# A change to a kernel

A Trainium2 kernel in raw Bass. Each change is traced through the code before it is run; then its result is given, and at the end why.

## The inputs

From the reference program:

~~~python
kernel_name = 'mk_recurrent_d1_jaxref_r8_6d21a3'
_drawn_inputs = setup_inputs
def setup_inputs(seed: int=0):
    np.random.seed(seed)
    _w = jnp.asarray
    def _L0_attn_setup():
        import math
        import jax, jax.numpy as jnp
        import numpy as np
        D_MODEL = 128
        N_HEADS = 16
        D_K = D_MODEL // N_HEADS
        THETA = 10000.0
        def _rope(t, cos, sin):
            B, H, S, d = t.shape
            tp = t.reshape(B, H, S, d // 2, 2)
            even, odd = (tp[..., 0], tp[..., 1])
            r_even = even * cos - odd * sin
            r_odd = even * sin + odd * cos
            return jnp.stack([r_even, r_odd], axis=-1).reshape(B, H, S, d)
        key = jax.random.key(seed)
        k1, k2, k3 = jax.random.split(key, 3)
        B, S = (2, 256)
        x = jax.random.normal(k1, (B, S, D_MODEL), dtype=jnp.float32)
        std_qkv = math.sqrt(2.0 / (D_MODEL + 3 * D_MODEL))
        std_out = math.sqrt(2.0 / (D_MODEL + D_MODEL))
        w_qkv = jnp.clip(jax.random.normal(k2, (3 * D_MODEL, D_MODEL), dtype=jnp.float32) * std_qkv, -3 * std_qkv, 3 * std_qkv)
        b_qkv = jnp.zeros((3 * D_MODEL,), dtype=jnp.float32)
        w_out = jnp.clip(jax.random.normal(k3, (D_MODEL, D_MODEL), dtype=jnp.float32) * std_out, -3 * std_out, 3 * std_out)
        b_out = jnp.zeros((D_MODEL,), dtype=jnp.float32)
        return {'x': x, 'w_qkv': w_qkv, 'b_qkv': b_qkv, 'w_out': w_out, 'b_out': b_out}
    _L0_attn_in = _L0_attn_setup()
    def _L0_ffn_setup():
        import jax, jax.numpy as jnp
        import numpy as np
        EPS = 1e-05
        def _quantize(W):
            gamma = jnp.mean(jnp.abs(W))
            return jnp.clip(jnp.round(W / (gamma + EPS)), -1.0, 1.0)
        key = jax.random.key(seed)
        k_x, k_w1, k_b1, k_w2, k_b2 = jax.random.split(key, 5)
        n_embd = 128
        d_ff = 4 * n_embd
        B, S = (4, 512)
        bound1 = 1.0 / np.sqrt(n_embd)
        bound2 = 1.0 / np.sqrt(d_ff)
        x = jax.random.normal(k_x, (B, S, n_embd), dtype=jnp.float32)
        W1 = jax.random.uniform(k_w1, (d_ff, n_embd), jnp.float32, -bound1, bound1)
        b1 = jax.random.uniform(k_b1, (d_ff,), jnp.float32, -bound1, bound1)
        W2 = jax.random.uniform(k_w2, (n_embd, d_ff), jnp.float32, -bound2, bound2)
        b2 = jax.random.uniform(k_b2, (n_embd,), jnp.float32, -bound2, bound2)
        return {'x': x, 'W1': W1, 'b1': b1, 'W2': W2, 'b2': b2}
    _L0_ffn_in = _L0_ffn_setup()
    _d = {'L0_attn_x': _L0_attn_in['x'], 'L0_attn_w_qkv': _L0_attn_in['w_qkv'], 'L0_attn_b_qkv': _L0_attn_in['b_qkv'], 'L0_attn_w_out': _L0_attn_in['w_out'], 'L0_attn_b_out': _L0_attn_in['b_out'], 'L0_ffn_W1': _L0_ffn_in['W1'], 'L0_ffn_b1': _L0_ffn_in['b1'], 'L0_ffn_W2': _L0_ffn_in['W2'], 'L0_ffn_b2': _L0_ffn_in['b2']}
    _x0 = _d['L0_attn_x']
    _d['L0_attn_x'] = jax.random.normal(jax.random.fold_in(jax.random.key(seed), 1), (16, 256, 128), dtype=_x0.dtype)
    del _x0
    return _d
def setup_inputs(seed=0):
    import zlib
    import numpy as np
    out = dict(_drawn_inputs(seed))
    spreads = {'L0_attn_b_qkv': (0.0, 0.1), 'L0_attn_b_out': (0.0, 0.1)}
    factors = {'L0_ffn_b1': 8.0, 'L0_ffn_b2': 200.0}
    for name, (base, spread) in spreads.items():
        noise = np.random.default_rng([zlib.crc32(name.encode()), seed]).standard_normal(out[name].shape)
        drawn = base * np.exp(spread * noise) if base else spread * noise
        out[name] = jnp.asarray(drawn.astype(out[name].dtype))
    for name, factor in factors.items():
        out[name] = (out[name] * factor).astype(out[name].dtype)
    return out
~~~

## The kernel

This version passes the check below. Parts that the changes do not touch are left out, as marked.

~~~python
from contextlib import ExitStack
import concourse.bass as bass
from concourse import mybir
F32 = mybir.dt.float32
BF16 = mybir.dt.bfloat16
F16 = mybir.dt.float16
ALU = mybir.AluOpType
ACT = mybir.ActivationFunctionType
AX_X = mybir.AxisListType.X
P = 128
DK = 8
QUAD = 32
LN_EPS = 1e-5
Q_EPS = 1e-5
SUM_EPS = 1e-8
Z_MIN = -87.0
MASKED = -1e30
PARTS = 3
ROWS = DK * PARTS * PARTS
SHIFT_ROWS = ROWS + PARTS
AHEAD = 4
STEPS = 12
PASS1 = 15
PASS2 = 31
def attention_ffn_gate(nc, x, w_qkv_t, b_qkv_all, w_out_t, b_out_col, w1_t, w1_rows, b1_cols,
                       w2_t, w2_rows, b2_col, ident_in, mask_in, rope_in, out):
    B, S, D = x.shape
    T = S // P
    H = D // DK
    F = w1_t.shape[1]
    FB = F // P
    G = H // 4
    SCALE = float(DK) ** -0.5
    NT = B * T
    HEADW = DK + 1
    assert T == 2 and D == P and G == 4 and FB == 4 and 3 * G == STEPS
    UNITS = [(g, kb, qb) for g in range(G) for kb, qb in ((0, 0), (0, 1), (1, 1))]
    NU = len(UNITS)
    with ExitStack() as ctx:
        def sb(name, shape, dt=F32):
            return ctx.enter_context(nc.sbuf_tensor(name, shape, dt))
        def sem(name):
            return ctx.enter_context(nc.semaphore(name))
# ... lines 44 to 47 left out
        rope = sb("rope", [P, T, 4 * DK])
# ... lines 49 to 56 left out
        w2n = sb("w2n", [P, F])
        b1 = sb("b1", [P, FB])
        b2 = sb("b2", [P, 1])
        wabs = sb("wabs", [P, 2])
        gam = sb("gam", [P, 2])
        thr = sb("thr", [P, 2, 2])
        lowq = sb("lowq", [P, 2, F])
        w1q = sb("w1q", [P, F], F16)
        w2q = sb("w2q", [P, FB, D])
# ... lines 66 to 74 left out
        qk = sb("qk", [P, T, 2 * D])
        vaug = sb("vaug", [P, AHEAD, T, H, HEADW])
        rot_a = sb("rot_a", [P, T, 2 * D])
        rot_b = sb("rot_b", [P, T, 2 * D])
        rot = sb("rot", [P, T, 2 * D])
        rem = sb("rem", [P, T, 2 * D])
        parts = sb("parts", [P, PARTS, T, 2, D], BF16)
        partsT = sb("partsT", [P, 2, PARTS, S], BF16)
        qstack = sb("qstack", [P, AHEAD, H, S], BF16)
        kstack = sb("kstack", [P, AHEAD, H, S], BF16)
        mx = sb("mx", [P, 3, H])
        mrem = sb("mrem", [P, T, H])
        mparts = sb("mparts", [P, T, P // H, H], BF16)
        mT = sb("mT", [PARTS * H, S], BF16)
# ... lines 89 to 92 left out
        onorm = sb("onorm", [P, T, D])
        onT = sb("onT", [P, S])
        hT = sb("hT", [P, FB, S])
        zc = sb("zc", [P, S])
        e_z = sb("e_z", [P, S])
        den = sb("den", [P, S])
        sig = sb("sig", [P, S])
        gT = sb("gT", [P, AHEAD, S])
        sg = sb("sg", [P, S])
        res = sb("res", [P, 2, T, D])
        s1 = ctx.enter_context(nc.psum_tensor("s1", [P, 2, 512], F32))
        s2 = ctx.enter_context(nc.psum_tensor("s2", [P, 2, 512], F32))
        pv = ctx.enter_context(nc.psum_tensor("pv", [P, 2, 512], F32))
        misc = ctx.enter_context(nc.psum_tensor("misc", [P, 2, 512], F32))
# ... lines 107 to 118 left out
        weights_ready = sem("weights_ready")
# ... lines 120 to 129 left out
        qk_ready = sem("qk_ready")
        v_ready = sem("v_ready")
        v_ones = sem("v_ones")
        mmax_ready = sem("mmax_ready")
        rope_terms = sem("rope_terms")
        rotated = sem("rotated")
# ... lines 136 to 140 left out
        partsT_ready = sem("partsT_ready")
        s1_ps = sem("s1_ps")
        max_ready = sem("max_ready")
        shift_step = sem("shift_step")
        mT_ps = sem("mT_ps")
        mT_ready = sem("mT_ready")
# ... lines 147 to 154 left out
        onorm_ready = sem("onorm_ready")
        onT_ps = sem("onT_ps")
        onT_ready = sem("onT_ready")
        h_ps = sem("h_ps")
        h_ready = sem("h_ready")
        z_ps = sem("z_ps")
        zc_ready = sem("zc_ready")
        e_ready = sem("e_ready")
        silu_step = sem("silu_step")
        g_ready = sem("g_ready")
        s_ps = sem("s_ps")
        sg_ready = sem("sg_ready")
        sgT_ps = sem("sgT_ps")
        res_ready = sem("res_ready")
        JOBS = [
            (0, "xnT", [(xnT_ready, 1, 1), (xnT_hi_ready, 1, 1)]),
            (48, "onT", [(onT_ready, 1, 1)]),
            (1, "qkv0", [(qk_ready, 2, 1), (v_ready, 2, 1)]),
            (49, "proj", [(sg_ready, 1, 1)]),
            (2, "qkv1", [(qk_ready, 2, 2), (v_ready, 2, 2)]),
            (26, "h0", [(h_ready, FB, 2)]),
            (27, "h1", [(h_ready, FB, 4)]),
            (51, "back", [(res_ready, 1, 1)]),
            (28, "shift", [(mT_ready, 1, 1)]),
            (30, "z", [(g_ready, 1, 1)]),
            (9, "partsq", [(partsT_ready, 2, 1)]),
            (9, "partsk", [(partsT_ready, 2, 2)]),
            (46, "o0", [(onorm_ready, 1, 1)]),
            (46, "o1", [(onorm_ready, 1, 1)]),
        ]
        assert all(a[0] % STEPS <= b[0] % STEPS for a, b in zip(JOBS, JOBS[1:]))
        BANK = {name: n % 2 for n, (_, name, _) in enumerate(JOBS)}
        assert (BANK["o0"], BANK["o1"]) == (0, 1)
        NJ = len(JOBS)
        def at_step(table, step, t, known):
            for row in table:
                lag = row[0] // STEPS
                if row[0] % STEPS == step and 0 <= known - lag < B:
                    yield t - lag, known - lag, row
        def iterations(eng, body):
            for t in range(AHEAD):
                body(t, t)
            with eng.Fori(AHEAD, B - AHEAD + 1, AHEAD) as t0:
                for j in range(AHEAD):
                    body(t0 + j, AHEAD + j)
            for t in range(B, B + AHEAD):
                body(t, t)
        FIRST_PASS = [(PASS1 + u, u) for u in range(NU)]
        SECOND_PASS = [(PASS2 + u, u) for u in range(NU)]
        scratch = nc.dram_tensor("scratch", [2, 2, PARTS, D, S], BF16, kind="Internal").ap()
        block = ctx.enter_context(nc.Block())
        @block.sync
        def _(sp):
            half = NT // 2
            xt = x.rearrange("b (i p) d -> p (b i) d", p=P)
            sp.dma_start(xs[:, 0:half, :], xt[:, 0:half, :]).then_inc(x_loaded[0], 16)
            for dst, src in ((ident, ident_in), (mask, mask_in), (rope, rope_in)):
                sp.dma_start(dst[:], src).then_inc(consts_loaded, 16)
            for dst, src in ((wqkv, w_qkv_t), (bqkv, b_qkv_all), (wout, w_out_t), (bout, b_out_col),
                             (w1, w1_t), (w1n, w1_rows), (w2, w2_t), (w2n, w2_rows), (b1, b1_cols),
                             (b2, b2_col)):
                sp.dma_start(dst[:], src).then_inc(weights_loaded, 16)
            sp.dma_start(xs[:, half:NT, :], xt[:, half:NT, :]).then_inc(x_loaded[1], 16)
            sp.wait_ge(stack_ones, 1)
            def spread(b, kb, side):
                sp.wait_ge(partsT_ready, 2 * b + side + 1)
                sp.dma_start(scratch[kb % 2, side].rearrange("c p s -> p c s"), partsT[:, side, :, :]
                             ).then_inc(spread_out[side], 16)
            def stack(b, kb, side):
                sp.wait_ge(spread_out[side], 16 * (b + 1))
                if side == 0:
                    src = scratch[kb % 2, 0].rearrange("c (d h) s -> (c d) (h s)", d=DK)
                    sp.dma_start(qstack[0:ROWS, kb % AHEAD, :, :].rearrange("p h s -> p (h s)"),
                                 src.unsqueeze(1).broadcast_to([PARTS * DK, PARTS, H * S])
                                 ).then_inc(stacks_loaded[kb % 2], 16)
                    return
                for n in range(PARTS):
                    rows = slice(DK * PARTS * n, DK * PARTS * (n + 1))
                    sp.dma_start(kstack[rows, kb % AHEAD, :, :].rearrange("p h s -> p (h s)"),
                                 scratch[kb % 2, 1].rearrange("c (d h) s -> d c (h s)", d=DK)
                                 ).then_inc(stacks_loaded[kb % 2], 16)
            def shift(b, kb):
                sp.wait_ge(mT_ready, b + 1)
                for c in range(PARTS):
                    sp.dma_start(qstack[ROWS + c:ROWS + c + 1, kb % AHEAD, :, :],
                                 mT[H * c:H * (c + 1), :]).then_inc(shifts_loaded, 16)
            def store(b, kb):
                sp.wait_ge(res_ready, b + 1)
                sp.dma_start(out[bass.ds(b, 1), :, :].rearrange("o (i p) d -> p (o i) d", p=P),
                             res[:, kb % 2, :, :]).then_inc(stored[kb % 2], 16)
            WORK = [(28, shift), (52, store), (9, spread, 0), (9, spread, 1), (10, stack, 0), (10, stack, 1)]
            def iteration(t, known):
                for step in range(STEPS):
                    for b, kb, (_, what, *args) in at_step(WORK, step, t, known):
                        what(b, kb, *args)
            iterations(sp, iteration)
            for s in stored:
                sp.wait_ge(s, 16 * B // 2)
        @block.tensor
        def _(pe):
            pe.wait_ge(abs_ready, 3)
            nc.tensor.matmul(misc[:, 0, 0:2], ones[:, :], wabs[:, :], start=True, stop=True).then_inc(gamma_sum, 1)
            pe.wait_ge(weights_ready, 2)
            pe.wait_ge(consts_ready, 2)
            pe.wait_ge(pv_zeroed, 1)
            pe.wait_ge(weights_loaded, 160)
            def job_bank(n, t, known):
                for back in range(2, 4 * NJ, 2):
                    m, it = (n - back) % NJ, (n - back) // NJ
                    lag = JOBS[m][0] // STEPS
                    if 0 <= known + it - lag < B:
                        for s, per, at in JOBS[m][2]:
                            pe.wait_ge(s, per * (t + it - lag) + at)
                        return
            def job(n, t, known, name, b, kb):
# ... lines 270 to 306 left out
                    mm.then_inc(h_ps, 1)
                elif name == "z":
                    pe.wait_ge(h_ready, FB * b + FB)
                    for f in range(FB):
                        mm = nc.tensor.matmul(bank[:, 0:S], w2q[:, f, :], hT[:, f, :], start=f == 0, stop=f == FB - 1)
                    mm.then_inc(z_ps, 1)
                elif name in ("o0", "o1"):
                    i = int(name[-1])
                    pe.wait_ge(oT_ready, G * b + G)
# ... lines 316 to 326 left out
                elif name == "back":
                    pe.wait_ge(sg_ready, b + 1)
                    for i in range(T):
                        mm = nc.tensor.transpose(bank[:, P * i:P * (i + 1)], sg[:, P * i:P * (i + 1)], ident[:, :])
                    mm.then_inc(sgT_ps, 1)
            def pass1(b, kb, u):
                g, key, query = UNITS[u]
                if u == 0:
                    pe.wait_ge(stacks_loaded[kb % 2], 16 * (1 + PARTS) // 2 * (b - kb % 2) + 16 * (1 + PARTS))
                if kb > 0 or u >= 2:
                    pe.wait_ge(max_ready, NU * b + u - 1)
                bank = s1[:, u % 2, :]
                diagonal = key == query
                if diagonal:
                    nc.tensor.matmul(bank.rearrange("p (h k) -> p h k", h=4), ident_bf[:, :],
                                     mask_bf[:, :].unsqueeze(1).broadcast_to([P, 4, P]), start=True, stop=False)
                for j in range(4):
                    h = 4 * g + j
                    mm = nc.tensor.matmul(bank[:, P * j:P * (j + 1)],
                                          qstack[0:ROWS, kb % AHEAD, h, P * query:P * (query + 1)],
                                          kstack[0:ROWS, kb % AHEAD, h, P * key:P * (key + 1)],
                                          start=not diagonal, stop=not diagonal or j == 3)
                mm.then_inc(s1_ps, 1)
            def pass2(b, kb, u):
                g, key, query = UNITS[u]
                if u == 0:
                    pe.wait_ge(shifts_loaded, 16 * PARTS * (b + 1))
                if kb > 0 or u >= 2:
                    pe.wait_ge(exp_ready, NU * b + u - 1)
                for j in range(4):
                    h = 4 * g + j
                    mm = nc.tensor.matmul(s2[:, u % 2, P * j:P * (j + 1)],
                                          kstack[0:SHIFT_ROWS, kb % AHEAD, h, P * key:P * (key + 1)],
                                          qstack[0:SHIFT_ROWS, kb % AHEAD, h, P * query:P * (query + 1)],
                                          start=True, stop=True)
                mm.then_inc(s2_ps, 1)
            def weigh(b, kb, g):
                pe.wait_ge(causal_ready, 2 * G * b + 2 * g + 2)
                pe.wait_ge(exp_ready, NU * b + 3 * g + 3)
                pe.wait_ge(v_ready, 2 * b + 2)
                if kb > 0 or g >= 2:
                    pe.wait_ge(oT_ready, G * b + g - 1)
                for j in range(4):
                    nc.tensor.matmul(pv[QUAD * j:QUAD * j + HEADW, g % 2, 0:S], vaug[:, kb % AHEAD, 0, 4 * g + j, :],
                                     probs[:, 3 * g:3 * g + 2, j, :], start=True, stop=False)
                for j in range(4):
                    mm = nc.tensor.matmul(pv[QUAD * j:QUAD * j + HEADW, g % 2, P:S], vaug[:, kb % AHEAD, 1, 4 * g + j, :],
                                          probs[:, 3 * g + 2, j, :], start=False, stop=True)
                mm.then_inc(pv_ps, 1)
            WEIGH = [(PASS2 + 3 * g + 4, g) for g in range(G)]
            def iteration(t, known):
                for step in range(STEPS):
                    for b, kb, (_, u) in at_step(FIRST_PASS, step, t, known):
                        pass1(b, kb, u)
                    for b, kb, (_, u) in at_step(SECOND_PASS, step, t, known):
                        pass2(b, kb, u)
                    for b, kb, row in at_step(JOBS, step, t, known):
                        job(JOBS.index(row), t, known, row[1], b, kb)
                    for b, kb, (_, g) in at_step(WEIGH, step, t, known):
                        weigh(b, kb, g)
            iterations(pe, iteration)
        @block.vector
        def _(dve):
# ... lines 390 to 410 left out
            for n, (w, q) in enumerate(((w1[:, :], w1q[:, :]), (w2flat, w2qflat))):
                dve.tensor_scalar(lowq[:, n, :], w, thr[:, 1, n:n + 1], None, ALU.is_lt).then_inc(quant_step, 1)
                dve.wait_ge(quant_step, 4 + n)
                nc.vector.scalar_tensor_tensor(q, w, thr[:, 0, n:n + 1], lowq[:, n, :], ALU.is_gt,
                                               ALU.subtract).then_inc(weights_ready, 1)
            for tile in range(NT):
                if tile % (NT // 2) == 0:
                    dve.wait_ge(x_loaded[tile // (NT // 2)], 16)
                nc.vector.bn_stats(stats[:, tile, :], xs[:, tile, :]).then_inc(stat_step, 1)
# ... lines 420 to 428 left out
            def maxima(b, kb, u):
                g, key, query = UNITS[u]
                dve.wait_ge(s1_ps, NU * b + u + 1)
                if u == 0 and kb > 0:
                    dve.wait_ge(shift_step, 4 * b)
                slot = {(0, 0): 0, (1, 1): 1, (0, 1): 2}[(key, query)]
                nc.vector.tensor_reduce(mx[:, slot, 4 * g:4 * g + 4], s1[:, u % 2, :].rearrange("p (h k) -> p h k", h=4),
                                        axis=AX_X, op=ALU.max).then_inc(max_ready, 1)
            def normalise(b, kb):
                if kb > 0:
                    dve.wait_ge(xnT_ps, b)
                for i in range(T):
                    tile = T * b + i
                    ti = bass.ds(tile, 1)
                    dve.tensor_scalar(xn[:, i:i + 1, :], xs[:, ti, :], mv_of(tile), rstd_of(tile),
                                      ALU.subtract, ALU.mult).then_inc(xn_ready, 1)
            def mv_of(tile):
                return mv[:, bass.ds(tile, 1), 0]
            def rstd_of(tile):
                return rstd[:, bass.ds(tile, 1)]
# ... lines 449 to 459 left out
            def partsT_copy(b, kb, side):
                dve.wait_ge(partsT_ps, 2 * b + side + 1)
                if kb > 0:
                    dve.wait_ge(spread_out[side], 16 * b)
                name = ("partsq", "partsk")[side]
                dve.tensor_copy(partsT[:, side, :, :],
                                misc[:, BANK[name], :].bitcast(BF16)[:, 0:PARTS * S].rearrange("p (c s) -> p c s", c=PARTS)
                                ).then_inc(partsT_ready, 1)
            def shift(b, kb):
                dve.wait_ge(max_ready, NU * b + NU)
                if kb > 0:
                    dve.wait_ge(mT_ps, b)
                dve.tensor_tensor(mx[:, 1, :], mx[:, 1, :], mx[:, 2, :], ALU.max).then_inc(mmax_ready, 1)
                dve.wait_ge(mmax_ready, b + 2)
                m = mx[:, 0:2, :]
                dve.tensor_scalar(mparts[:, :, 0, :], m, -1.0, None, ALU.mult).then_inc(shift_step, 1)
                dve.wait_ge(shift_step, 4 * b + 1)
                nc.vector.scalar_tensor_tensor(mrem[:, :, :], m, -1.0, mparts[:, :, 0, :], ALU.mult,
                                               ALU.subtract).then_inc(shift_step, 1)
# ... lines 479 to 482 left out
            def mT_copy(b, kb):
                dve.wait_ge(mT_ps, b + 1)
                if kb > 0:
                    dve.wait_ge(shifts_loaded, 16 * PARTS * b)
                dve.tensor_copy(mT[:, :], misc[0:PARTS * H, BANK["shift"], :].bitcast(BF16)[:, 0:S]).then_inc(mT_ready, 1)
            def onorm_make(b, kb):
# ... lines 489 to 496 left out
                dve.tensor_tensor(onorm[:, :, :].rearrange("p i (h d) -> p (i h) d", d=DK),
                                  heads[:, :, :, 0:DK].rearrange("p i h d -> p (i h) d"),
                                  linv[:, :, :].rearrange("p i h -> p (i h)").unsqueeze(2).broadcast_to([P, T * H, DK]),
                                  ALU.mult).then_inc(onorm_ready, 1)
            def clamp(b, kb):
                dve.wait_ge(z_ps, b + 1)
                if kb > 0:
                    dve.wait_ge(e_ready, b)
                dve.tensor_scalar(zc[:, :], misc[:, BANK["z"], 0:S], b2[:, :], Z_MIN, ALU.add, ALU.max).then_inc(zc_ready, 1)
            def silu(b, kb):
                dve.wait_ge(e_ready, b + 1)
                dve.tensor_scalar(den[:, :], e_z[:, :], 1.0, None, ALU.add).then_inc(silu_step, 1)
                dve.wait_ge(silu_step, 2 * b + 1)
                nc.vector.reciprocal(sig[:, :], den[:, :]).then_inc(silu_step, 1)
                dve.wait_ge(silu_step, 2 * b + 2)
                nc.vector.scalar_tensor_tensor(gT[:, kb % AHEAD, :], misc[:, BANK["z"], 0:S], b2[:, :], sig[:, :],
                                               ALU.add, ALU.mult).then_inc(g_ready, 1)
            def gate(b, kb):
                dve.wait_ge(s_ps, b + 1)
                if kb > 0:
                    dve.wait_ge(sgT_ps, b)
                nc.vector.scalar_tensor_tensor(sg[:, :], misc[:, BANK["proj"], 0:S], bout[:, :], gT[:, kb % AHEAD, :],
                                               ALU.add, ALU.mult).then_inc(sg_ready, 1)
            def residual(b, kb):
                dve.wait_ge(sgT_ps, b + 1)
                if kb >= 2:
                    dve.wait_ge(stored[kb % 2], 8 * (b - kb % 2))
                dve.tensor_tensor(res[:, kb % 2, :, :], xs[:, bass.ds(T * b, T), :],
                                  misc[:, BANK["back"], 0:S].rearrange("p (i d) -> p i d", i=T), ALU.add).then_inc(res_ready, 1)
            WORK = [
                (0, normalise), (27, shift), (28, mT_copy), (1, qkv, 0), (2, qkv, 1), (9, partsT_copy, 0),
                (9, partsT_copy, 1), (46, onorm_make), (49, gate), (51, residual), (30, clamp), (31, silu),
            ]
            def iteration(t, known):
                for step in range(STEPS):
                    for b, kb, (_, what, *args) in at_step(WORK, step, t, known):
                        what(b, kb, *args)
                    for b, kb, (_, u) in at_step(FIRST_PASS, step, t, known):
                        maxima(b, kb, u)
            iterations(dve, iteration)
        @block.scalar
        def _(act):
            act.wait_ge(stat_step, 2 * NT + 1)
            nc.scalar.activation(std[:, :], mv[:, :, 1], ACT.Sqrt).then_inc(std_ready, 1)
            act.wait_ge(weights_ready, 2)
            def exponentials(b, kb, u):
                g = u // 3
                act.wait_ge(s2_ps, NU * b + u + 1)
                if kb > 0:
                    act.wait_ge(pv_ps, G * (b - 1) + g + 1)
                nc.scalar.activation(probs[:, u, :, :].rearrange("p h q -> p (h q)"), s2[:, u % 2, :], ACT.Exp,
                                     scale=SCALE).then_inc(exp_ready, 1)
            def xnT_copies(b, kb):
                src = misc[:, BANK["xnT"], 0:S]
                act.wait_ge(xnT_ps, b + 1)
                if kb >= 2:
                    act.wait_ge(qkv_ps, 2 * (b - 1))
                    act.wait_ge(xnT_lo_ready, b - 1)
                nc.scalar.copy(xnT[:, kb % 2, :], src).then_inc(xnT_ready, 1)
                if kb >= AHEAD:
                    act.wait_ge(h_ps, 2 * (b - AHEAD + 1))
                nc.scalar.copy(xnT_hi[:, kb % AHEAD, :], src).then_inc(xnT_hi_ready, 1)
            def high(b, kb):
                act.wait_ge(rotated, b + 1)
                if kb > 0:
                    act.wait_ge(partsT_ps, 2 * b)
                nc.scalar.copy(parts_flat(0), rot_flat).then_inc(part_hi, 1)
            def middle(b, kb):
                act.wait_ge(part_rem, b + 1)
                nc.scalar.copy(parts_flat(1), rem_flat).then_inc(part_mid, 1)
            rot_flat = rot[:, :, :].rearrange("p i n -> p (i n)")
            rem_flat = rem[:, :, :].rearrange("p i n -> p (i n)")
            def parts_flat(c):
                return parts[:, c, :, :, :].rearrange("p i s n -> p (i s n)")
            def hidden(b, kb, half):
                act.wait_ge(h_ps, 2 * b + half + 1)
                if kb > 0 and half == 0:
                    act.wait_ge(z_ps, b)
                for f in range(2):
                    n = 2 * half + f
                    nc.scalar.activation(hT[:, n, :], misc[:, BANK[f"h{half}"], S * f:S * (f + 1)], ACT.Relu,
                                         bias=b1[:, n:n + 1]).then_inc(h_ready, 1)
            def exp_z(b, kb):
                act.wait_ge(zc_ready, b + 1)
                if kb > 0:
                    act.wait_ge(silu_step, 2 * b)
                nc.scalar.activation(e_z[:, :], zc[:, :], ACT.Exp, scale=-1.0).then_inc(e_ready, 1)
            def oT_copy(b, kb, g):
                act.wait_ge(pv_ps, G * b + g + 1)
                if kb > 0 and g == 0:
                    act.wait_ge(o_ps, 2 * b)
                nc.scalar.copy(oT[:, g, :], pv[:, g % 2, 0:S]).then_inc(oT_ready, 1)
            def onT_copy(b, kb):
                act.wait_ge(onT_ps, b + 1)
                if kb > 0:
                    act.wait_ge(s_ps, b)
                nc.scalar.copy(onT[:, :], misc[:, BANK["onT"], 0:S]).then_inc(onT_ready, 1)
            WORK = [
                (0, xnT_copies), (48, onT_copy), (26, hidden, 0), (27, hidden, 1), (5, high), (7, middle),
                (31, exp_z), *((PASS2 + 3 * g + 5, oT_copy, g) for g in range(G)),
            ]
            def iteration(t, known):
                for step in range(STEPS):
                    for b, kb, (_, what, *args) in at_step(WORK, step, t, known):
                        what(b, kb, *args)
                    for b, kb, (_, u) in at_step(SECOND_PASS, step, t, known):
                        exponentials(b, kb, u)
            iterations(act, iteration)
        @block.gpsimd
        def _(pool):
            pool.wait_ge(consts_loaded, 48)
            def low_x(b, kb):
                pool.wait_ge(xnT_ready, b + 1)
                pool.wait_ge(xnT_hi_ready, b + 1)
                if kb >= AHEAD:
                    pool.wait_ge(h_ps, 2 * (b - AHEAD + 1))
                pool.tensor_tensor(xnT_lo[:, kb % AHEAD, :], xnT[:, kb % 2, :], xnT_hi[:, kb % AHEAD, :],
                                   ALU.subtract).then_inc(xnT_lo_ready, 1)
            def rotate(b, kb):
                pool.wait_ge(qk_ready, 2 * b + 2)
                for i in range(T):
                    pair = lambda t, o: t[:, i, :].rearrange("p (n e h) -> p n e h", e=2, h=H)[:, :, o, :]
                    table = lambda a, n: rope[:, i, a:a + n].unsqueeze(2).broadcast_to([P, n, H])
                    if i == 0 and kb > 0:
                        pool.wait_ge(rotated, b)
                    pool.tensor_tensor(rot_a[:, i, :].rearrange("p (n h) -> p n h", h=H),
                                       qk[:, i, :].rearrange("p (n h) -> p n h", h=H), table(0, 2 * DK), ALU.mult
                                       ).then_inc(rope_terms, 1)
                    pool.tensor_tensor(pair(rot_b, 0), pair(qk, 1), table(2 * DK, DK), ALU.mult).then_inc(rope_terms, 1)
                    pool.tensor_tensor(pair(rot_b, 1), pair(qk, 0), table(3 * DK, DK), ALU.mult).then_inc(rope_terms, 1)
                pool.wait_ge(rope_terms, 6 * b + 6)
                if kb > 0:
                    pool.wait_ge(part_hi, b)
                    pool.wait_ge(part_rem, b)
                pool.tensor_tensor(rot_flat, rot_a[:, :, :].rearrange("p i n -> p (i n)"),
                                   rot_b[:, :, :].rearrange("p i n -> p (i n)"), ALU.add).then_inc(rotated, 1)
            rot_flat = rot[:, :, :].rearrange("p i n -> p (i n)")
            rem_flat = rem[:, :, :].rearrange("p i n -> p (i n)")
            def parts_flat(c):
                return parts[:, c, :, :, :].rearrange("p i s n -> p (i s n)")
            def remainder(b, kb):
                pool.wait_ge(part_hi, b + 1)
                pool.wait_ge(rotated, b + 1)
                if kb > 0:
                    pool.wait_ge(part_lo, b)
                    pool.wait_ge(part_mid, b)
                pool.tensor_tensor(rem_flat, rot_flat, parts_flat(0), ALU.subtract).then_inc(part_rem, 1)
            def low(b, kb):
                pool.wait_ge(part_mid, b + 1)
                pool.wait_ge(part_rem, b + 1)
                pool.tensor_tensor(parts_flat(2), rem_flat, parts_flat(1), ALU.subtract).then_inc(part_lo, 1)
            def causal(b, kb, u):
                if UNITS[u][1] != UNITS[u][2]:
                    return
                pool.wait_ge(exp_ready, NU * b + u + 1)
                pool.sem_inc(exp_seen, 1)
                nc.gpsimd.affine_select(out=probs[:, u, :, :], in_=probs[:, u, :, :], pattern=[[0, 4], [1, P]],
                                        compare_op=ALU.is_ge, fill=0.0, base=0, channel_multiplier=-1
                                        ).then_inc(causal_ready, 1)
            WORK = [(1, low_x), (2, rotate), (6, remainder), (7, low)]
            def iteration(t, known):
                for step in range(STEPS):
                    for b, kb, (_, what, *args) in at_step(WORK, step, t, known):
                        what(b, kb, *args)
                    for b, kb, (_, u) in at_step(SECOND_PASS, step, t, known):
                        causal(b, kb, u)
            iterations(pool, iteration)
def kernel(L0_attn_x, L0_attn_w_qkv, L0_attn_b_qkv, L0_attn_w_out, L0_attn_b_out, L0_ffn_W1, L0_ffn_b1,
           L0_ffn_W2, L0_ffn_b2):
    import numpy as np
    import concourse.bacc as bacc
    from concourse.bass_utils import run_bass_kernel_spmd
    x = np.ascontiguousarray(L0_attn_x)
    B, S, D = x.shape
    F = L0_ffn_W1.shape[0]
    tall = np.ascontiguousarray
    ident = np.eye(P, dtype=np.float32)
    mask = np.where(np.arange(P)[None, :] > np.arange(P)[:, None], np.float32(MASKED), np.float32(0))
    freq = np.float32(10000.0) ** (-np.arange(0, DK, 2, dtype=np.float32) / np.float32(DK))
    angle = np.arange(S, dtype=np.float32)[:, None] * freq[None, :]
    cos, sin = np.cos(angle), np.sin(angle)
    rope = np.concatenate([np.tile(np.repeat(cos, 2, axis=1), (1, 2)), np.tile(-sin, (1, 2)), np.tile(sin, (1, 2))], axis=1)
    rope = rope.reshape(S // P, P, 4 * DK).transpose(1, 0, 2)
    by_feature = np.arange(D).reshape(D // DK, DK).T.reshape(-1)
    order = np.concatenate([by_feature, D + by_feature, 2 * D + np.arange(D)])
    arrays = {
        "x": x,
        "w_qkv_t": tall(np.asarray(L0_attn_w_qkv)[order].T),
        "b_qkv_all": tall(np.broadcast_to(np.asarray(L0_attn_b_qkv)[order][None, :], (P, 3 * D))),
        "w_out_t": tall(np.asarray(L0_attn_w_out).T),
        "b_out_col": tall(np.asarray(L0_attn_b_out)[:, None]),
        "w1_t": tall(np.asarray(L0_ffn_W1).T),
        "w1_rows": tall(np.asarray(L0_ffn_W1).reshape(F // P, P, D).transpose(1, 0, 2)),
        "b1_cols": tall(np.asarray(L0_ffn_b1).reshape(F // P, P).T),
        "w2_t": tall(np.asarray(L0_ffn_W2).T.reshape(F // P, P, D).transpose(1, 0, 2)),
        "w2_rows": tall(np.asarray(L0_ffn_W2)),
        "b2_col": tall(np.asarray(L0_ffn_b2)[:, None]),
        "ident_in": ident, "mask_in": tall(mask), "rope_in": tall(rope),
    }
    nc = bacc.Bacc("TRN2", target_bir_lowering=False, num_devices=1)
    args = [nc.dram_tensor(n, a.shape, mybir.dt.from_np(a.dtype), kind="ExternalInput").ap() for n, a in arrays.items()]
    args.append(nc.dram_tensor("y", x.shape, F32, kind="ExternalOutput").ap())
    attention_ffn_gate(nc, *args)
    return run_bass_kernel_spmd(nc, [arrays], core_ids=[0]).results[0]["y"]
~~~

## The check

Each version is built for the chip and then run in the instruction-level simulator with its race detector on. The run must end, and the outputs must be finite and agree with the reference within bounds. A version can fail by a data race, a semaphore race, a deadlock, NaN or inf, wrong values, a read of memory that it has not written, or a refusal by the build. The simulator fills memory that was never written with NaN and refuses most reads of bytes that still belong to an earlier tile.

## Change 1, to the kernel above

~~~diff
--- before.py
+++ after.py
@@ -13,15 +13,14 @@
 LN_EPS = 1e-5
 Q_EPS = 1e-5
 SUM_EPS = 1e-8
-Z_MIN = -87.0
 MASKED = -1e30
 PARTS = 3
 ROWS = DK * PARTS * PARTS
 SHIFT_ROWS = ROWS + PARTS
 AHEAD = 4
 STEPS = 12
-PASS1 = 15
-PASS2 = 31
+PASS1 = 16
+PASS2 = 33
 def attention_ffn_gate(nc, x, w_qkv_t, b_qkv_all, w_out_t, b_out_col, w1_t, w1_rows, b1_cols,
                        w2_t, w2_rows, b2_col, ident_in, mask_in, rope_in, out):
     B, S, D = x.shape
@@ -57,6 +56,7 @@
         w2n = sb("w2n", [P, F])
         b1 = sb("b1", [P, FB])
         b2 = sb("b2", [P, 1])
+        b2half = sb("b2half", [P, 1])
         wabs = sb("wabs", [P, 2])
         gam = sb("gam", [P, 2])
         thr = sb("thr", [P, 2, 2])
@@ -82,7 +82,7 @@
         partsT = sb("partsT", [P, 2, PARTS, S], BF16)
         qstack = sb("qstack", [P, AHEAD, H, S], BF16)
         kstack = sb("kstack", [P, AHEAD, H, S], BF16)
-        mx = sb("mx", [P, 3, H])
+        mx = sb("mx", [P, 2, 3, H])
         mrem = sb("mrem", [P, T, H])
         mparts = sb("mparts", [P, T, P // H, H], BF16)
         mT = sb("mT", [PARTS * H, S], BF16)
@@ -93,10 +93,8 @@
         onorm = sb("onorm", [P, T, D])
         onT = sb("onT", [P, S])
         hT = sb("hT", [P, FB, S])
-        zc = sb("zc", [P, S])
-        e_z = sb("e_z", [P, S])
-        den = sb("den", [P, S])
-        sig = sb("sig", [P, S])
+        zh = sb("zh", [P, S])
+        th = sb("th", [P, S])
         gT = sb("gT", [P, AHEAD, S])
         sg = sb("sg", [P, S])
         res = sb("res", [P, 2, T, D])
@@ -158,9 +156,8 @@
         h_ps = sem("h_ps")
         h_ready = sem("h_ready")
         z_ps = sem("z_ps")
-        zc_ready = sem("zc_ready")
-        e_ready = sem("e_ready")
-        silu_step = sem("silu_step")
+        zh_ready = sem("zh_ready")
+        tanh_ready = sem("tanh_ready")
         g_ready = sem("g_ready")
         s_ps = sem("s_ps")
         sg_ready = sem("sg_ready")
@@ -168,19 +165,19 @@
         res_ready = sem("res_ready")
         JOBS = [
             (0, "xnT", [(xnT_ready, 1, 1), (xnT_hi_ready, 1, 1)]),
-            (48, "onT", [(onT_ready, 1, 1)]),
             (1, "qkv0", [(qk_ready, 2, 1), (v_ready, 2, 1)]),
-            (49, "proj", [(sg_ready, 1, 1)]),
-            (2, "qkv1", [(qk_ready, 2, 2), (v_ready, 2, 2)]),
-            (26, "h0", [(h_ready, FB, 2)]),
-            (27, "h1", [(h_ready, FB, 4)]),
-            (51, "back", [(res_ready, 1, 1)]),
-            (28, "shift", [(mT_ready, 1, 1)]),
-            (30, "z", [(g_ready, 1, 1)]),
-            (9, "partsq", [(partsT_ready, 2, 1)]),
-            (9, "partsk", [(partsT_ready, 2, 2)]),
-            (46, "o0", [(onorm_ready, 1, 1)]),
-            (46, "o1", [(onorm_ready, 1, 1)]),
+            (49, "o0", [(onorm_ready, 1, 1)]),
+            (49, "o1", [(onorm_ready, 1, 1)]),
+            (51, "onT", [(onT_ready, 1, 1)]),
+            (3, "qkv1", [(qk_ready, 2, 2), (v_ready, 2, 2)]),
+            (52, "proj", [(sg_ready, 1, 1)]),
+            (40, "h1", [(h_ready, FB, 4)]),
+            (29, "shift", [(mT_ready, 1, 1)]),
+            (54, "back", [(res_ready, 1, 1)]),
+            (42, "z", [(zh_ready, 1, 1), (tanh_ready, 1, 1)]),
+            (33, "h0", [(h_ready, FB, 2)]),
+            (10, "partsq", [(partsT_ready, 2, 1)]),
+            (10, "partsk", [(partsT_ready, 2, 2)]),
         ]
         assert all(a[0] % STEPS <= b[0] % STEPS for a, b in zip(JOBS, JOBS[1:]))
         BANK = {name: n % 2 for n, (_, name, _) in enumerate(JOBS)}
@@ -242,7 +239,7 @@
                 sp.wait_ge(res_ready, b + 1)
                 sp.dma_start(out[bass.ds(b, 1), :, :].rearrange("o (i p) d -> p (o i) d", p=P),
                              res[:, kb % 2, :, :]).then_inc(stored[kb % 2], 16)
-            WORK = [(28, shift), (52, store), (9, spread, 0), (9, spread, 1), (10, stack, 0), (10, stack, 1)]
+            WORK = [(29, shift), (55, store), (10, spread, 0), (11, spread, 1), (11, stack, 0), (11, stack, 1)]
             def iteration(t, known):
                 for step in range(STEPS):
                     for b, kb, (_, what, *args) in at_step(WORK, step, t, known):
@@ -254,7 +251,7 @@
         def _(pe):
             pe.wait_ge(abs_ready, 3)
             nc.tensor.matmul(misc[:, 0, 0:2], ones[:, :], wabs[:, :], start=True, stop=True).then_inc(gamma_sum, 1)
-            pe.wait_ge(weights_ready, 2)
+            pe.wait_ge(weights_ready, 3)
             pe.wait_ge(consts_ready, 2)
             pe.wait_ge(pv_zeroed, 1)
             pe.wait_ge(weights_loaded, 160)
@@ -307,9 +304,8 @@
                     mm.then_inc(h_ps, 1)
                 elif name == "z":
                     pe.wait_ge(h_ready, FB * b + FB)
-                    for f in range(FB):
-                        mm = nc.tensor.matmul(bank[:, 0:S], w2q[:, f, :], hT[:, f, :], start=f == 0, stop=f == FB - 1)
-                    mm.then_inc(z_ps, 1)
+                    for f in range(FB // 2):
+                        nc.tensor.matmul(bank[:, 0:S], w2q[:, f, :], hT[:, f, :], start=f == 0, stop=False)
                 elif name in ("o0", "o1"):
                     i = int(name[-1])
                     pe.wait_ge(oT_ready, G * b + G)
@@ -329,6 +325,10 @@
                     for i in range(T):
                         mm = nc.tensor.transpose(bank[:, P * i:P * (i + 1)], sg[:, P * i:P * (i + 1)], ident[:, :])
                     mm.then_inc(sgT_ps, 1)
+            def z_rest(b, kb):
+                for f in range(FB // 2, FB):
+                    mm = nc.tensor.matmul(misc[:, BANK["z"], 0:S], w2q[:, f, :], hT[:, f, :], start=False, stop=f == FB - 1)
+                mm.then_inc(z_ps, 1)
             def pass1(b, kb, u):
                 g, key, query = UNITS[u]
                 if u == 0:
@@ -373,7 +373,7 @@
                     mm = nc.tensor.matmul(pv[QUAD * j:QUAD * j + HEADW, g % 2, P:S], vaug[:, kb % AHEAD, 1, 4 * g + j, :],
                                           probs[:, 3 * g + 2, j, :], start=False, stop=True)
                 mm.then_inc(pv_ps, 1)
-            WEIGH = [(PASS2 + 3 * g + 4, g) for g in range(G)]
+            WEIGH = [(PASS2 + 3 * g + 5, weigh, g) for g in range(G)] + [(43, z_rest)]
             def iteration(t, known):
                 for step in range(STEPS):
                     for b, kb, (_, u) in at_step(FIRST_PASS, step, t, known):
@@ -382,8 +382,8 @@
                         pass2(b, kb, u)
                     for b, kb, row in at_step(JOBS, step, t, known):
                         job(JOBS.index(row), t, known, row[1], b, kb)
-                    for b, kb, (_, g) in at_step(WEIGH, step, t, known):
-                        weigh(b, kb, g)
+                    for b, kb, (_, what, *args) in at_step(WEIGH, step, t, known):
+                        what(b, kb, *args)
             iterations(pe, iteration)
         @block.vector
         def _(dve):
@@ -413,6 +413,7 @@
                 dve.wait_ge(quant_step, 4 + n)
                 nc.vector.scalar_tensor_tensor(q, w, thr[:, 0, n:n + 1], lowq[:, n, :], ALU.is_gt,
                                                ALU.subtract).then_inc(weights_ready, 1)
+            dve.tensor_scalar(b2half[:, :], b2[:, :], 0.5, None, ALU.mult).then_inc(weights_ready, 1)
             for tile in range(NT):
                 if tile % (NT // 2) == 0:
                     dve.wait_ge(x_loaded[tile // (NT // 2)], 16)
@@ -429,10 +430,10 @@
             def maxima(b, kb, u):
                 g, key, query = UNITS[u]
                 dve.wait_ge(s1_ps, NU * b + u + 1)
-                if u == 0 and kb > 0:
-                    dve.wait_ge(shift_step, 4 * b)
+                if u == 0 and kb > 1:
+                    dve.wait_ge(shift_step, 4 * (b - 1))
                 slot = {(0, 0): 0, (1, 1): 1, (0, 1): 2}[(key, query)]
-                nc.vector.tensor_reduce(mx[:, slot, 4 * g:4 * g + 4], s1[:, u % 2, :].rearrange("p (h k) -> p h k", h=4),
+                nc.vector.tensor_reduce(mx[:, kb % 2, slot, 4 * g:4 * g + 4], s1[:, u % 2, :].rearrange("p (h k) -> p h k", h=4),
                                         axis=AX_X, op=ALU.max).then_inc(max_ready, 1)
             def normalise(b, kb):
                 if kb > 0:
@@ -469,9 +470,9 @@
                 dve.wait_ge(max_ready, NU * b + NU)
                 if kb > 0:
                     dve.wait_ge(mT_ps, b)
-                dve.tensor_tensor(mx[:, 1, :], mx[:, 1, :], mx[:, 2, :], ALU.max).then_inc(mmax_ready, 1)
+                dve.tensor_tensor(mx[:, kb % 2, 1, :], mx[:, kb % 2, 1, :], mx[:, kb % 2, 2, :], ALU.max).then_inc(mmax_ready, 1)
                 dve.wait_ge(mmax_ready, b + 2)
-                m = mx[:, 0:2, :]
+                m = mx[:, kb % 2, 0:2, :]
                 dve.tensor_scalar(mparts[:, :, 0, :], m, -1.0, None, ALU.mult).then_inc(shift_step, 1)
                 dve.wait_ge(shift_step, 4 * b + 1)
                 nc.vector.scalar_tensor_tensor(mrem[:, :, :], m, -1.0, mparts[:, :, 0, :], ALU.mult,
@@ -498,18 +499,13 @@
                                   heads[:, :, :, 0:DK].rearrange("p i h d -> p (i h) d"),
                                   linv[:, :, :].rearrange("p i h -> p (i h)").unsqueeze(2).broadcast_to([P, T * H, DK]),
                                   ALU.mult).then_inc(onorm_ready, 1)
-            def clamp(b, kb):
+            def half_z(b, kb):
                 dve.wait_ge(z_ps, b + 1)
-                if kb > 0:
-                    dve.wait_ge(e_ready, b)
-                dve.tensor_scalar(zc[:, :], misc[:, BANK["z"], 0:S], b2[:, :], Z_MIN, ALU.add, ALU.max).then_inc(zc_ready, 1)
+                dve.tensor_scalar(zh[:, :], misc[:, BANK["z"], 0:S], b2[:, :], 0.5, ALU.add, ALU.mult).then_inc(zh_ready, 1)
             def silu(b, kb):
-                dve.wait_ge(e_ready, b + 1)
-                dve.tensor_scalar(den[:, :], e_z[:, :], 1.0, None, ALU.add).then_inc(silu_step, 1)
-                dve.wait_ge(silu_step, 2 * b + 1)
-                nc.vector.reciprocal(sig[:, :], den[:, :]).then_inc(silu_step, 1)
-                dve.wait_ge(silu_step, 2 * b + 2)
-                nc.vector.scalar_tensor_tensor(gT[:, kb % AHEAD, :], misc[:, BANK["z"], 0:S], b2[:, :], sig[:, :],
+                dve.wait_ge(zh_ready, b + 1)
+                dve.wait_ge(tanh_ready, b + 1)
+                nc.vector.scalar_tensor_tensor(gT[:, kb % AHEAD, :], th[:, :], 1.0, zh[:, :],
                                                ALU.add, ALU.mult).then_inc(g_ready, 1)
             def gate(b, kb):
                 dve.wait_ge(s_ps, b + 1)
@@ -524,21 +520,21 @@
                 dve.tensor_tensor(res[:, kb % 2, :, :], xs[:, bass.ds(T * b, T), :],
                                   misc[:, BANK["back"], 0:S].rearrange("p (i d) -> p i d", i=T), ALU.add).then_inc(res_ready, 1)
             WORK = [
-                (0, normalise), (27, shift), (28, mT_copy), (1, qkv, 0), (2, qkv, 1), (9, partsT_copy, 0),
-                (9, partsT_copy, 1), (46, onorm_make), (49, gate), (51, residual), (30, clamp), (31, silu),
+                (0, normalise), (1, qkv, 0), (50, onorm_make), (3, qkv, 1), (28, shift), (29, mT_copy),
+                (53, gate), (54, residual), (43, half_z), (44, silu), (10, partsT_copy, 0), (11, partsT_copy, 1),
             ]
             def iteration(t, known):
                 for step in range(STEPS):
+                    for b, kb, (_, u) in at_step(FIRST_PASS, step, t, known):
+                        maxima(b, kb, u)
                     for b, kb, (_, what, *args) in at_step(WORK, step, t, known):
                         what(b, kb, *args)
-                    for b, kb, (_, u) in at_step(FIRST_PASS, step, t, known):
-                        maxima(b, kb, u)
             iterations(dve, iteration)
         @block.scalar
         def _(act):
             act.wait_ge(stat_step, 2 * NT + 1)
             nc.scalar.activation(std[:, :], mv[:, :, 1], ACT.Sqrt).then_inc(std_ready, 1)
-            act.wait_ge(weights_ready, 2)
+            act.wait_ge(weights_ready, 3)
             def exponentials(b, kb, u):
                 g = u // 3
                 act.wait_ge(s2_ps, NU * b + u + 1)
@@ -557,7 +553,7 @@
                     act.wait_ge(h_ps, 2 * (b - AHEAD + 1))
                 nc.scalar.copy(xnT_hi[:, kb % AHEAD, :], src).then_inc(xnT_hi_ready, 1)
             def high(b, kb):
-                act.wait_ge(rotated, b + 1)
+                act.wait_ge(rotated, 2 * b + 2)
                 if kb > 0:
                     act.wait_ge(partsT_ps, 2 * b)
                 nc.scalar.copy(parts_flat(0), rot_flat).then_inc(part_hi, 1)
@@ -576,11 +572,12 @@
                     n = 2 * half + f
                     nc.scalar.activation(hT[:, n, :], misc[:, BANK[f"h{half}"], S * f:S * (f + 1)], ACT.Relu,
                                          bias=b1[:, n:n + 1]).then_inc(h_ready, 1)
-            def exp_z(b, kb):
-                act.wait_ge(zc_ready, b + 1)
-                if kb > 0:
-                    act.wait_ge(silu_step, 2 * b)
-                nc.scalar.activation(e_z[:, :], zc[:, :], ACT.Exp, scale=-1.0).then_inc(e_ready, 1)
+            def tanh_z(b, kb):
+                act.wait_ge(z_ps, b + 1)
+                if kb > 0:
+                    act.wait_ge(g_ready, b)
+                nc.scalar.activation(th[:, :], misc[:, BANK["z"], 0:S], ACT.Tanh, scale=0.5,
+                                     bias=b2half[:, :]).then_inc(tanh_ready, 1)
             def oT_copy(b, kb, g):
                 act.wait_ge(pv_ps, G * b + g + 1)
                 if kb > 0 and g == 0:
@@ -592,15 +589,15 @@
                     act.wait_ge(s_ps, b)
                 nc.scalar.copy(onT[:, :], misc[:, BANK["onT"], 0:S]).then_inc(onT_ready, 1)
             WORK = [
-                (0, xnT_copies), (48, onT_copy), (26, hidden, 0), (27, hidden, 1), (5, high), (7, middle),
-                (31, exp_z), *((PASS2 + 3 * g + 5, oT_copy, g) for g in range(G)),
+                (0, xnT_copies), (51, onT_copy), (33, hidden, 0), (40, hidden, 1), (6, high), (8, middle),
+                (43, tanh_z), *((PASS2 + 3 * g + 6, oT_copy, g) for g in range(G)),
             ]
             def iteration(t, known):
                 for step in range(STEPS):
+                    for b, kb, (_, u) in at_step(SECOND_PASS, step, t, known):
+                        exponentials(b, kb, u)
                     for b, kb, (_, what, *args) in at_step(WORK, step, t, known):
                         what(b, kb, *args)
-                    for b, kb, (_, u) in at_step(SECOND_PASS, step, t, known):
-                        exponentials(b, kb, u)
             iterations(act, iteration)
         @block.gpsimd
         def _(pool):
@@ -612,31 +609,29 @@
                     pool.wait_ge(h_ps, 2 * (b - AHEAD + 1))
                 pool.tensor_tensor(xnT_lo[:, kb % AHEAD, :], xnT[:, kb % 2, :], xnT_hi[:, kb % AHEAD, :],
                                    ALU.subtract).then_inc(xnT_lo_ready, 1)
-            def rotate(b, kb):
-                pool.wait_ge(qk_ready, 2 * b + 2)
-                for i in range(T):
-                    pair = lambda t, o: t[:, i, :].rearrange("p (n e h) -> p n e h", e=2, h=H)[:, :, o, :]
-                    table = lambda a, n: rope[:, i, a:a + n].unsqueeze(2).broadcast_to([P, n, H])
-                    if i == 0 and kb > 0:
-                        pool.wait_ge(rotated, b)
-                    pool.tensor_tensor(rot_a[:, i, :].rearrange("p (n h) -> p n h", h=H),
-                                       qk[:, i, :].rearrange("p (n h) -> p n h", h=H), table(0, 2 * DK), ALU.mult
-                                       ).then_inc(rope_terms, 1)
-                    pool.tensor_tensor(pair(rot_b, 0), pair(qk, 1), table(2 * DK, DK), ALU.mult).then_inc(rope_terms, 1)
-                    pool.tensor_tensor(pair(rot_b, 1), pair(qk, 0), table(3 * DK, DK), ALU.mult).then_inc(rope_terms, 1)
-                pool.wait_ge(rope_terms, 6 * b + 6)
+            def rotate(b, kb, i):
+                pool.wait_ge(qk_ready, 2 * b + i + 1)
+                pair = lambda t, o: t[:, i, :].rearrange("p (n e h) -> p n e h", e=2, h=H)[:, :, o, :]
+                table = lambda a, n: rope[:, i, a:a + n].unsqueeze(2).broadcast_to([P, n, H])
+                if kb > 0:
+                    pool.wait_ge(rotated, 2 * (b - 1) + i + 1)
+                pool.tensor_tensor(rot_a[:, i, :].rearrange("p (n h) -> p n h", h=H),
+                                   qk[:, i, :].rearrange("p (n h) -> p n h", h=H), table(0, 2 * DK), ALU.mult
+                                   ).then_inc(rope_terms, 1)
+                pool.tensor_tensor(pair(rot_b, 0), pair(qk, 1), table(2 * DK, DK), ALU.mult).then_inc(rope_terms, 1)
+                pool.tensor_tensor(pair(rot_b, 1), pair(qk, 0), table(3 * DK, DK), ALU.mult).then_inc(rope_terms, 1)
+                pool.wait_ge(rope_terms, 6 * b + 3 * i + 3)
                 if kb > 0:
                     pool.wait_ge(part_hi, b)
                     pool.wait_ge(part_rem, b)
-                pool.tensor_tensor(rot_flat, rot_a[:, :, :].rearrange("p i n -> p (i n)"),
-                                   rot_b[:, :, :].rearrange("p i n -> p (i n)"), ALU.add).then_inc(rotated, 1)
+                pool.tensor_tensor(rot[:, i, :], rot_a[:, i, :], rot_b[:, i, :], ALU.add).then_inc(rotated, 1)
             rot_flat = rot[:, :, :].rearrange("p i n -> p (i n)")
             rem_flat = rem[:, :, :].rearrange("p i n -> p (i n)")
             def parts_flat(c):
                 return parts[:, c, :, :, :].rearrange("p i s n -> p (i s n)")
             def remainder(b, kb):
                 pool.wait_ge(part_hi, b + 1)
-                pool.wait_ge(rotated, b + 1)
+                pool.wait_ge(rotated, 2 * b + 2)
                 if kb > 0:
                     pool.wait_ge(part_lo, b)
                     pool.wait_ge(part_mid, b)
@@ -653,13 +648,13 @@
                 nc.gpsimd.affine_select(out=probs[:, u, :, :], in_=probs[:, u, :, :], pattern=[[0, 4], [1, P]],
                                         compare_op=ALU.is_ge, fill=0.0, base=0, channel_multiplier=-1
                                         ).then_inc(causal_ready, 1)
-            WORK = [(1, low_x), (2, rotate), (6, remainder), (7, low)]
+            WORK = [(1, low_x), (2, rotate, 0), (4, rotate, 1), (7, remainder), (8, low)]
             def iteration(t, known):
                 for step in range(STEPS):
+                    for b, kb, (_, u) in at_step(SECOND_PASS, step, t, known):
+                        causal(b, kb, u)
                     for b, kb, (_, what, *args) in at_step(WORK, step, t, known):
                         what(b, kb, *args)
-                    for b, kb, (_, u) in at_step(SECOND_PASS, step, t, known):
-                        causal(b, kb, u)
             iterations(pool, iteration)
 def kernel(L0_attn_x, L0_attn_w_qkv, L0_attn_b_qkv, L0_attn_w_out, L0_attn_b_out, L0_ffn_W1, L0_ffn_b1,
            L0_ffn_W2, L0_ffn_b2):
~~~

### Trace

1. Hunks in the diff's order.
 - Constants: `Z_MIN` goes; `PASS1` 16, `PASS2` 33.
 - Buffers: `b2half`, `zh` and `th` are added; `zc`, `e_z`, `den` and `sig` go; `mx` gains a leading 2.
 - Semaphores: `zh_ready` and `tanh_ready` replace `zc_ready`, `e_ready` and `silu_step`.
 - `JOBS` reordered; z is now released by `zh_ready` and `tanh_ready`.
 - SP: shift 29, store 55, spreads 10 and 11, stacks 11.
 - PE: `weights_ready` 3; z split into `z` (42) and `z_rest` (43); weigh at `PASS2+3g+5`.
 - DVE: `b2half` write; `mx[:, kb % 2, ...]`; `half_z` and a new `silu`; a new `WORK` order; maxima ahead of `WORK`.
 - ACT: `tanh_z`; `high` waits `2 * b + 2`; exponentials ahead of `WORK`.
 - Pool: `rotate` split by i; `causal` ahead of `WORK`.

2. `JOBS` by index, step mod 12 and bank: 0 xnT 0/b0, 1 qkv0 1/b1, 2 o0 1/b0, 3 o1 1/b1, 4 onT 3/b0, 5 qkv1 3/b1, 6 proj 4/b0, 7 h1 4/b1, 8 shift 5/b0, 9 back 6/b1, 10 z 6/b0, 11 h0 9/b1, 12 partsq 10/b0, 13 partsk 10/b1. The steps never fall, and o0 and o1 give (0, 1), so both asserts hold.

3. `weights_ready`: two increments from the quantise loop plus one from `b2half` make 3. PE and ACT wait 3, so the bias `b2half` is written before `tanh_z` reads it. `weights_loaded` 160 is not visibly awaited before `b2` is read on DVE, because lines 390 to 410 are left out; no guess is made.

4. `mx`: maxima(b, 0) waits `shift_step` 4(b-1). Shift(b-2) ends at 4(b-2)+4 = 4(b-1), so the slot's earlier readers are finished. Maxima(b+1, 0) at step 4 now precedes shift(b) on DVE but writes the other half, and shift(b) waits `max_ready` 12b+12, reached at step 3. Lines 479 to 482 are left out.

5. z split: `z` (lag 3, step 6) opens bank 0 with `start=f == 0`, and `z_rest` (lag 3, step 7) adds with `start=False`. Does another bank-0 job come between? The next is partsq at step 10, behind `zh_ready` and `tanh_ready`. The sum stays intact. `hT`: hidden(b+1, 0), at iteration b+3 step 9, waits `z_ps` b+1, which `z_rest` increments. h0(b) is in iteration b+2 and h1(b) in b+3 step 4, so `h_ps` and `h_ready` still count h0, h1, h0 in order.

6. Values: `zh` = 0.5(z+b2) and `th` = tanh(0.5z + 0.5b2), so (th+1)·zh = (z+b2)·sigmoid(z+b2). The formula agrees, and no clamp is needed.

7. `gT`: silu(b) is at iteration b+3 step 8 and gate(b) at b+4 step 5, both on DVE. z's release no longer waits `g_ready`. Is the read still ordered? The onT job waits `onorm_ready` through bank 0, an increment that DVE issues after silu(b); proj and `s_ps` follow, and gate waits `s_ps`. VectorE is a strict FIFO queue, so the chain covers it.

8. `half_z` (DVE, 43) and `tanh_z` (ACT, 43) both wait only `z_ps >= b + 1`, then both read `misc[:, BANK["z"], 0:S]`. Nothing orders the two reads. The Trainium skill's PSUM page says that ScalarE and VectorE reading one bank × quadrant together raises `PSUM_COLLISION`, reads against reads included. The removed chain read it from DVE alone. On the chip this is a hazard on some timings; both accesses being reads, whether the race detector reports them is not shown. It stays open as a possible fault, first reached at t = 3, step 7.

9. Rotate: `rotated` is now 2 per batch. `high` and `remainder` wait 2b+2, and rotate(i) waits 2(b-1)+i+1 of the earlier batch. `rope_terms` 6b+3i+3 matches three increments per i. `rot` reuse waits `part_hi` b and `part_rem` b. These counts agree.

10. SP: stack(b+4) overwrites slot b%4 at iteration b+4 step 11; its last reader is pass2(b, 11) at 44, iteration b+3 step 8. partsq(b+4) on PE comes later, and `partsT_ready` carries that order to SP. Pass1(b+1)'s stack data is spread at steps 10 and 11, before its use at 16. No circle is found here.

11. Deadlock question: at each step, does an engine wait for something its own later work must release? Steps 0 to 4: qkv0 waits partsk's release (DVE step 11); o1 waits `qk_ready` from DVE step 1; onT waits `onorm_ready` from step 2; proj waits `onT_ready` from ACT step 3; h1 waits qkv1's release from DVE step 3. Each producer comes earlier or is free to run.

12. Step 5, index 8, shift. `job_bank(8, ...)` with back = 2 gives m = 6, proj, it = 0, lag 52 // 12 = 4. If 0 <= known-4, PE waits `sg_ready >= (t-4)+1`. Only `gate` increments `sg_ready`. The body of `job` that would call `job_bank` is left out; the function is printed only for this use, with the `n, t, known` that `job` receives.

13. DVE at step 5: `WORK` has `(29, mT_copy), (53, gate)`. 29 % 12 = 5 with lag 2; 53 % 12 = 5 with lag 4. `at_step` goes in table order, so mT_copy(t-2) is issued before gate(t-4).

14. By hand. t = 2: shift(0); proj, onT and o0 all have lag 4 and are inactive, so back = 8 finds xnT(2), already released. It runs. t = 3: the same with xnT(3).
 t = 4 (first loop trip, j = 0, known = 4): proj(0) is issued at step 4 and increments `s_ps` to 1. At step 5 PE reaches shift(2) and waits `sg_ready >= 1`. DVE, after maxima, reaches mT_copy(2): `dve.wait_ge(mT_ps, b + 1)`, which is 3. `mT_ps` stands at 2, and the third increment is shift(2) itself. gate(0), the first increment of `sg_ready`, sits behind mT_copy(2) on DVE.

15. Can anything break the circle? `mT_ps` comes from PE alone and `sg_ready` from DVE alone; both streams run in program order, so PE cannot skip shift(2) and DVE cannot skip mT_copy(2). In the version before, proj and gate stood at step 1 while shift and `mT_copy` stood at step 4, so the two never shared a step. The circle closes on every schedule.

16. Weighing. The certain fault is the PE/DVE circle at t = 4, step 5: PE waits `sg_ready` 1 while DVE waits `mT_ps` 3. The joint bank read of step 8 would be met a little earlier, at t = 3, but it depends on timing and on read pairs being reported. The run is expected to stop without ending.

Verdict before the run: it deadlocks (chance of passing: 4 in 100).

### Result

The version failed with a data race.

~~~text
PsumBankConflict: PSUM bank conflict (core 0): Activation READ(misc) and the earlier DVE READ(misc) both use PSUM bank 6, partitions 0-31, and nothing orders them: the earlier instruction is DVE instruction #154 and engine Activation is only synchronized with DVE instructions through #151.
Prior Instruction I-2860 : DVE TensorScalarPtr wait:S[z_ps]>=1 out=[dt.float32@zh_set:[[256, 128], [1, 256]]] in=[dt.float32@misc_set:[[1024, 128], [1, 256]], dt.float32@b2_set:[[1, 128], [1, 1]], 0.5] op0=AluOpType.add reverse0=False op1=AluOpType.mult reverse1=False apply_transpose=False is_tensor_scalar_addr=False is_scalar_tensor_tensor=False is_tensor_tensor_scan=False negate_second_output=False  update:S[zh_ready]++1
Current Instruction I-3756 : ACT Activation wait:S[z_ps]>=1 out=[dt.float32@th_set:[[256, 128], [1, 256]]] in=[dt.float32@misc_set:[[1024, 128], [1, 256]], dt.float32@b2half_set:[[1, 128], [1, 1]], 0.5, 0] func=ActivationFunctionType.Tanh  update:S[tanh_ready]++1
~~~

## Trying a fix

Step 8 found it: `tanh_z` (ACT, I-3756) and `half_z` (DVE #154, I-2860) read bank 6 on `z_ps` alone. ACT needs `zh_ready`, which waits for that read. The separate circle of steps 12 to 15 needs gate ahead of `mT_copy`.

~~~diff
--- before.py
+++ after.py
@@ -521,6 +521,6 @@
                                   misc[:, BANK["back"], 0:S].rearrange("p (i d) -> p i d", i=T), ALU.add).then_inc(res_ready, 1)
             WORK = [
-                (0, normalise), (1, qkv, 0), (50, onorm_make), (3, qkv, 1), (28, shift), (29, mT_copy),
-                (53, gate), (54, residual), (43, half_z), (44, silu), (10, partsT_copy, 0), (11, partsT_copy, 1),
+                (0, normalise), (1, qkv, 0), (50, onorm_make), (3, qkv, 1), (28, shift), (53, gate),
+                (29, mT_copy), (54, residual), (43, half_z), (44, silu), (10, partsT_copy, 0), (11, partsT_copy, 1),
             ]
             def iteration(t, known):
@@ -575,4 +575,5 @@
             def tanh_z(b, kb):
                 act.wait_ge(z_ps, b + 1)
+                act.wait_ge(zh_ready, b + 1)
                 if kb > 0:
                     act.wait_ge(g_ready, b)
~~~

`zh_ready` b+1 comes only after `half_z` has read the bank, and `half_z` waits for nothing from `tanh_z`, so the new wait closes no circle. At step 5 gate needs only `s_ps` from step 4; its `sg_ready` frees the shift job, which feeds `mT_copy`. The remaining risk lies in left-out waits of qkv, `onorm_make` and `job`, above all one that counts `rotated`, now doubled. Chance of passing: 82 in 100.

The patched version passed the check.

The run confirms that the check finds neither the joint read nor a circle in the patched version, which was not run on a chip. The wait cures the fault and gives up the two reads' overlap. Moving `gate` was not tested alone. "on `z_ps` alone" holds for batch 0; with `kb > 0`, `tanh_z` also waits `g_ready`. "gate needs only `s_ps`" is false: with `kb > 0` it also waits `sgT_ps`.

## Why change 1 failed

The rule, from the PSUM page of the Trainium skill: VectorE and ScalarE may not access one PSUM bank × quadrant unordered, reads included. Before the change `exp_z` read `zc` behind `zc_ready`, so DVE alone read z's sum in the bank. On a chip, reads that overlap raise an error status and mostly return wrong data.

The trace in hindsight. Step 8 found the exact pair, bank and moment, then left it open: "whether the race detector reports them is not shown". The result files two reads that nothing orders as a data race, and the page cited in that step includes reads against reads. Step 16 repeats the error by saying that it "depends on timing"; for a detector of missing order, the lack of any wait suffices. Step 16 itself puts this place at t = 3, before the circle at t = 4, and so should have ranked it first. Step 8's "both wait only `z_ps >= b + 1`" holds in full for batch 0 alone: with `kb > 0`, `tanh_z` also waits `g_ready` b, which counts the earlier batches' `silu` and orders nothing against `half_z` of this batch.

The circle of steps 12 to 15 recounts correctly from the printed waits, given that `job` calls `job_bank`, whose call is left out. No run showed it: the first stopped at the joint read, and the patched version already puts `(53, gate)` before `(29, mT_copy)`.

In step 7 the chain's first link, from `silu` to the `onorm_ready` increment, rests on strict FIFO. A same-engine read after write can be stale on VectorE, but here the chain of waits through `onorm_ready` and `s_ps` orders `silu` before `gate`.

To carry over. When a change lets two different engines among ScalarE, VectorE and TensorE access one PSUM bank × quadrant, look for a wait, or a chain of waits, that orders the two accesses; without one it is a bank conflict even when neither writes. Rank faults by which is reached first.
